# A change to a kernel

A Trainium2 kernel in raw Bass. Each change is traced through the code before it is run; then its result is given, and at the end why.

## The inputs

From the reference program:

~~~python
kernel_name = 'mk_sandwich_d4_jaxref_r4_51ba25'
~~~

The reference program's inputs, by name, type and shape:

~~~text
L0_attn_x: float32 [4, 1024, 256]
L0_attn_w_q: float32 [256, 256]
L0_attn_w_k: float32 [256, 256]
L0_attn_w_v: float32 [256, 256]
L0_attn_w_o: float32 [256, 256]
L0_ffn_W: float32 [256, 256]
L0_ffn_b: float32 [256]
L0_ffn_lora_down: float32 [4, 100]
L0_ffn_lora_up: float32 [50, 4]
L0_ffn_down_aux: float32 [100, 256]
L0_ffn_up_aux: float32 [256, 50]
L1_attn_Wq: float32 [256, 256]
L1_attn_bq: float32 [256]
L1_attn_Wk: float32 [256, 32]
L1_attn_bk: float32 [32]
L1_attn_Wv: float32 [256, 32]
L1_attn_bv: float32 [32]
L1_attn_Wo: float32 [256, 256]
L1_attn_bo: float32 [256]
L1_ffn_gate_w: float32 [256, 16]
L1_ffn_gate_b: float32 [16]
L1_ffn_shared_wg: float32 [256, 128]
L1_ffn_shared_wu: float32 [256, 128]
L1_ffn_shared_wd: float32 [128, 256]
L1_ffn_experts_wg: float32 [16, 256, 128]
L1_ffn_experts_wu: float32 [16, 256, 128]
L1_ffn_experts_wd: float32 [16, 128, 256]
L2_attn_in_proj_w: float32 [1024, 256]
L2_attn_conv_w: float32 [512, 1, 4]
L2_attn_conv_b: float32 [512]
L2_attn_x_proj_w: float32 [96, 512]
L2_attn_dt_proj_w: float32 [512, 64]
L2_attn_dt_proj_b: float32 [512]
L2_attn_A_log: float32 [512, 16]
L2_attn_D: float32 [512]
L2_attn_out_proj_w: float32 [256, 512]
L2_ffn_w1_w: float32 [1024, 256]
L2_ffn_w1_s: float32 [1024]
L2_ffn_w2_w: float32 [1024, 256]
L2_ffn_w2_s: float32 [1024]
L2_ffn_h1_w: float32 [1024, 1024]
L2_ffn_h1_s: float32 [1024]
L2_ffn_h2_w: float32 [1024, 1024]
L2_ffn_h2_s: float32 [1024]
L2_ffn_w3_w: float32 [256, 1024]
L2_ffn_w3_s: float32 [256]
L3_attn_Wq: float32 [256, 256]
L3_attn_Wk: float32 [256, 256]
L3_attn_Wv: float32 [256, 256]
L3_attn_Wo: float32 [256, 256]
L3_attn_rel_emb: float32 [32, 16]
L3_ffn_W1: float32 [1024, 256]
L3_ffn_b1: float32 [1024]
L3_ffn_W2: float32 [256, 1024]
L3_ffn_b2: float32 [256]
~~~

## The kernel

This version passes the check below. Parts that the changes do not touch are left out, as marked.

~~~python
from contextlib import ExitStack
import numpy as np
import concourse.bass as bass
from concourse import mybir
F32 = mybir.dt.float32
BF16 = mybir.dt.bfloat16
I32 = mybir.dt.int32
U32 = mybir.dt.uint32
ALU = mybir.AluOpType
ACT = mybir.ActivationFunctionType
AX = mybir.AxisListType.X
P = 128
BATCH, SEQ, D = 4, 1024, 256
TOKENS = BATCH * SEQ
TILES = TOKENS // P
KC = D // P
BT = 4
TB = BT * P
NB = TILES // BT
SEQ_TILES = SEQ // P
HEADS, HD = 16, 16
# ... lines 22 to 24 left out
REACH = 92
# ... lines 26 to 37 left out
class Chip:
    def __init__(self, nc, ctx):
        self.nc = nc
        self.x = ctx.enter_context(nc.sbuf_tensor("x", [P, TILES, D], F32))
        self.ident = ctx.enter_context(nc.sbuf_tensor("ident", [P, P], F32))
        self.identb = ctx.enter_context(nc.sbuf_tensor("identb", [P, P], BF16))
        self.ones = ctx.enter_context(nc.sbuf_tensor("ones", [P, P], F32))
        self.eps = ctx.enter_context(nc.sbuf_tensor("eps", [P, BT], F32))
# ... lines 46 to 51 stand in the diff
        self.nc, self.ctx, self.name, self.sems = nc, ctx, name, []
        ctx.callback(self.release)
    def sb(self, name, shape, dt=F32):
        return self.ctx.enter_context(self.nc.sbuf_tensor(f"{self.name}_{name}", shape, dt))
    def sem(self, name):
        self.sems.append(self.nc.alloc_semaphore(f"{self.name}_{name}"))
        return self.sems[-1]
    def kept(self, name):
        return self.nc.alloc_semaphore(f"{self.name}_{name}")
    def release(self):
        for sem in self.sems:
            self.nc.gpsimd.sem_clear(sem)
            self.nc.release_semaphore(sem)
class Norm:
    def __init__(self, chip, s, name):
        self.chip, self.nc = chip, chip.nc
# ... lines 68 to 96 left out
        self.chip = chip
        self.rows = s.sb("rows", [P, BT, D])
# ... lines 99 to 106 left out
    def __init__(self, chip, s, source=None, turned=False, head=None):
        self.chip, self.nc, self.source, self.spread = chip, chip.nc, source, turned
        self.head, self.ahead = head, int(head is not None)
        self.rows = s.sb("pre_rows", [P, BT, D])
# ... lines 111 to 139 left out
        rows = self.head.rows if self.by_head(n) else self.rows
# ... lines 141 to 153 left out
class PostNorm:
    def __init__(self, chip, s, bank, source=None, banks=()):
        self.chip, self.nc = chip, chip.nc
# ... lines 157 to 161 left out
        self.rows = s.sb("post_rows", [P, BT, D])
        self.rows_ready = s.sem("post_rows_ready")
        self.added = s.sem("added")
# ... lines 165 to 169 left out
    def apply(self, v, n, parity=0):
        wait(v, self.added, n)
        self.norm.apply(v, lambda k: self.outs[parity][:, k, :], lambda k: self.rows[:, k, :], n)\
            .then_inc(self.rows_ready, 1)
    def gpsimd(self, g, n, x=None):
        self.norm.gpsimd(g, n)
# ... lines 176 to 269 stand in the diff
                            (chip.eps, LN_EPS), (chip.mhalf, -0.5)):
                nc.gpsimd.memset(t[:], fill)
            g.drain()
            for t in (chip.ident, chip.identb):
                last = nc.gpsimd.affine_select(out=t[:], in_=t[:], compare_op=ALU.not_equal, fill=1.0,
                                               base=0, pattern=[[-1, P]], channel_multiplier=1)
            last.then_inc(ident_ready, 1)
            g.wait_ge(ident_ready, 1)
            nc.gpsimd.tensor_tensor(chip.stack_ident[:], chip.identb[:, 0:32], chip.identb[:, 32:64], ALU.add)\
# ... lines 279 to 294 stand in the diff
def projection(chip, name, weight, bias=None, source=None, lora=None, turned=False, ahead=None, head=None, following=None):
# ... lines 296 to 298 left out
    with ExitStack() as ctx:
        s = Scope(nc, ctx, name)
        w = s.sb("w", [P, KC, D])
        xt = s.sb("xt", [P, 2, KC, TB])
        post = [SplitNorm(chip, s, f"post{i}") for i in range(2)]
        post_rows = [s.sb(f"post_rows{i}", [P, BT, D]) for i in range(2)]
        outs = [chip.psum[:, i:i + 2, :].rearrange("p b (k d) -> p (b k) d", d=D) for i in (2, 4, 6)]
        loaded, weight_ready = s.sem("loaded"), s.sem("weight_ready")
        turned_in, xt_ready, projected = s.sem("turned"), s.sem("xt_ready"), s.sem("projected")
        post_ready, added = s.sem("post_rows_ready"), s.sem("added")
# ... lines 309 to 327 left out
        block = ctx.enter_context(nc.Block())
# ... lines 329 to 334 left out
        def _(sp):
            sp.dma_start(w[:], weight.rearrange("(c p) n -> p c n", p=P)).then_inc(loaded, 16)
            if bias is not None:
                sp.dma_start(b_raw[:], bass.AP(tensor=bias.tensor, offset=bias.offset, ap=[[0, PARTS], [1, D]]))\
                    .then_inc(loaded, 16)
            if lora:
                for t, a in ((ld, down_t), (la, down_aux), (lu, up_t), (lx, up_aux_t)):
                    sp.dma_start(t[:], a).then_inc(loaded, 16)
            if ahead:
                ahead.load(sp)
# ... lines 345 to 450 left out
        def _(g):
            def add(n):
                g.wait_ge(post_ready, n + 1)
                x = block_rows(n)
                nc.gpsimd.tensor_tensor(x, x, post_rows[n % 2][:], ALU.add).then_inc(added, 1)
            if bias is not None:
                nc.gpsimd.memset(b_rows[:], 0.0)
                nc.gpsimd.memset(ones[:], 1.0)
                g.drain()
                g.sem_inc(cleared, 1)
            if own_norm:
                for n in (1, 2, 3):
                    pre[n % 2].gpsimd(g, (n - 1) // 2)
            for n in range(NB):
                post[n % 2].gpsimd(g, n // 2)
                if following and n == NB - 2:
                    following.gpsimd(g)
                if n:
                    add(n - 1)
                if own_norm and n + 4 < NB:
                    pre[n % 2].gpsimd(g, (n + 3) // 2)
        @block.scalar
        def _(act):
            def copy(n):
                wait(act, turned_in, n + 1)
                wait(act, projected, n - 1)
                nc.scalar.copy(xt[:, n % 2], chip.psum[:, 0:KC, :]).then_inc(xt_ready, 1)
# ... lines 478 to 498 left out
class Stacks:
    def __init__(self, chip, s, scratch, bias=None):
        self.scratch, self.bias = scratch, bias
# ... lines 502 to 505 left out
            self.table = s.sb("table", [P, 2, SEQ + (SEQ_TILES - 1) * P])
            self.band = s.sb("band", [P, 2, 2 * (P + REACH) - 32], BF16)
            self.bias_ready = [s.sem(f"band_ready{i}") for i in range(2)]
    def load(self, sp, head, b):
# ... lines 510 to 519 left out
        if self.bias:
            far = self.bias[2]
            sp.dma_start(self.q[b][STACK + 2:STACK + 2 + FAR_ROWS, :],
                         bass.AP(tensor=far.tensor, offset=far.offset + head * SEQ_TILES * SEQ,
                                 ap=[[HEADS * SEQ_TILES * SEQ, 3], [SEQ, SEQ_TILES], [1, SEQ]])).then_inc(self.ready[b], 16)
    def load_bias(self, sp, at, parity):
        bands, table = self.bias[0], self.bias[1]
        sp.dma_start(self.table[:, parity, :],
                     bass.AP(tensor=table.tensor, offset=table.offset + at,
                             ap=[[1, P], [1, SEQ + (SEQ_TILES - 1) * P]])).then_inc(self.bias_ready[parity], 16)
        sp.dma_start(self.band[0:STACK, parity, :],
# ... lines 531 to 537 stand in the diff
        w = s.sb("w", [P, 3, KC, D])
        pre = PreNorm(chip, s)
        parts = [s.sb(f"{j}_parts", [P, 3, KC * TB], BF16) for j in "qk"]
        rest = [s.sb(f"{j}_rest", [P, KC * TB]) for j in "qk"]
        loaded = s.sem("loaded")
# ... lines 543 to 545 left out
        middle_cut, cut = [s.sem("q_middle"), s.sem("k_middle")], [s.sem("q_cut"), s.sem("k_cut")]
        stored = [s.sem("q_stored"), s.sem("k_stored")]
# ... lines 548 to 553 left out
        banks = [chip.psum[:, 2:4, :], chip.psum[:, 4:6, :]]
        v_bank = chip.psum[:, 6:8, :].rearrange("p b (k d) -> p (b k) d", d=D)
        block = ctx.enter_context(nc.Block())
        flat = lambda t: t.rearrange("p c t -> p (c t)")
        stores = 96 if rope else 32
        @block.sync
        def _(sp):
            for j, m in enumerate((wq, wk, wv)):
                sp.dma_start(w[:, j], m.rearrange("(c p) n -> p c n", p=P)).then_inc(loaded, 16)
# ... lines 563 to 568 stand in the diff
            for n in range(NB):
                for j in range(2):
                    sp.wait_ge(cut[j], n + 1)
                    rows = scratch[j, :, :, n * TB:(n + 1) * TB]
                    if rope:
                        for part in range(3):
                            for c in range(KC):
                                to = rows[part].rearrange("(h c e) t -> c h e t", c=KC, e=HD // KC)[c]
                                sp.dma_start(to, parts[j][:, part, c * TB:(c + 1) * TB]).then_inc(stored[j], 16)
                    else:
                        for c in range(KC):
                            sp.dma_start(rows[:, c * P:(c + 1) * P, :].rearrange("a p t -> p a t"),
# ... lines 581 to 587 stand in the diff
            for j in range(2):
                sp.wait_ge(stored[j], stores * NB)
        @block.tensor
        def _(pe):
            pre.tensor(pe, 0)
            pe.wait_ge(loaded, 16 * (5 if rope else 7))
            def step(n, parity):
                wait(pe, pre.xt_ready, n + 1)
                xt = pre.xt[:, parity]
                for j, done in ((0, q_done), (1, k_done)):
                    wait(pe, used[j] if rope else rested[j], n)
# ... lines 599 to 646 left out
        def _(g):
            pre.gpsimd(g, 0)
            pre.gpsimd(g, 1)
            nc.gpsimd.memset(v_sb[:, :, :, HD:HD + 1], 1.0)
            if key_rows is None:
                g.drain()
                for stack in stacks.k:
                    nc.gpsimd.memset(stack[STACK:STACK + 2, :], 1.0)
                    g.drain()
            def step(n, parity):
                if rope:
                    for j in range(2):
                        wait(g, used[j], n + 1)
                        for o, op in enumerate((ALU.subtract, ALU.add)):
                            last = nc.gpsimd.tensor_tensor(value[j][:, o, :], rest[j][:, o * TB:(o + 1) * TB],
                                                           other[j][:, o, :], op)
                        last.then_inc(rotated[j], 1)
                if not (isinstance(n, int) and n >= NB - 2):
                    pre.gpsimd(g, n + 2)
            paired(g, NB, step)
        @block.vector
        def _(v):
# ... lines 669 to 676 left out
            def keep_rest(n, j):
# ... lines 678 to 680 left out
                else:
                    last = nc.vector.scalar_tensor_tensor(out=rest[j][:], in0=flat(banks[j]),
                                                          scalar=scale if j == 0 else 1.0, in1=parts[j][:, 0],
                                                          op0=ALU.mult, op1=ALU.subtract)
                last.then_inc(rested[j], 1)
# ... lines 686 to 692 stand in the diff
            def step(n, parity):
                more = not (isinstance(n, int) and n == NB - 1)
                if more:
                    pre.apply(v, n + 1)
                v.drain()
# ... lines 698 to 703 stand in the diff
                    keep_rest(n, j)
# ... lines 705 to 707 left out
def attention_core(chip, name, stacks, v_sb, y, scale):
    nc = chip.nc
    items = HEADS * BATCH
# ... lines 711 to 718 left out
    bias = stacks.bias
# ... lines 720 to 749 left out
        block = ctx.enter_context(nc.Block())
# ... lines 751 to 796 left out
            def load_bias(head, parity):
                at = head * 2 * SEQ
                if not isinstance(head, int):
                    at, scanned, added = sp.snap(at), sp.snap(32 * head - 32), sp.snap(64 * head - 64)
                    sp.wait_ge(s1_used, scanned)
                    sp.wait_ge(s2_ready, added)
                elif head >= 2:
                    sp.wait_ge(s1_used, 32 * (head - 1))
                    sp.wait_ge(s2_ready, 64 * (head - 1))
                stacks.load_bias(sp, at, parity)
# ... lines 807 to 962 left out
        def _(act):
            def exponential(item, b, t, half):
                slot = 2 * t + half
                scores = s2[S2_BANK[slot]]
                if slot == 0:
                    wait(act, pv_done, item - 1)
                wait(act, s2_ready, item * 2 * QT + slot + 1)
                nc.scalar.activation(columns(probs[b % 2][:, t, :], half * 512, (half + 1) * 512), scores, ACT.Exp,
                                     scale=scale).then_inc(s2_used, 1)
            def step(it, m, passes):
                for slot in range(16):
                    if "2" in passes:
                        exponential(it, m, slot // 2, slot % 2)
            steps(act, step)
class TernaryWeights:
    def __init__(self, chip, s, w1, b1, w2, b2):
        self.chip, self.sources = chip, (w1, b1, w2, b2)
# ... lines 980 to 982 left out
        self.sums, self.scratch = s.sb("sums", [P, 2]), s.sb("scratch", [P, KC * self.hidden])
        self.loaded, self.summed = s.sem("loaded"), s.sem("summed")
    def sum(self, act):
        act.wait_ge(self.loaded, 64)
        for i, w in enumerate((self.wa, self.wb)):
            wait(act, self.summed, i)
            self.chip.nc.scalar.activation(self.scratch[:], w[:].rearrange("p a b -> p (a b)"), ACT.Abs,
                                           accum_out=self.sums[:, i:i + 1]).then_inc(self.summed, 1)
    def load(self, sp):
        w1, b1, w2, b2 = self.sources
        sp.dma_start(self.wa[:], w1.rearrange("(c p) n -> p c n", p=P)).then_inc(self.loaded, 16)
# ... lines 994 to 1000 stand in the diff
    HT = hidden // P
# ... lines 1002 to 1004 left out
    with ExitStack() as ctx:
# ... lines 1006 to 1011 left out
        rows = s.sb("rows", [P, BT, D])
# ... lines 1013 to 1015 left out
        pre, post = Norm(chip, s, "pre"), PostNorm(chip, s, 2)
        totals, first_ternary, ternary = s.sem("totals"), s.sem("first_ternary"), s.sem("ternary")
        b_cut, b_spread, ones_ready = s.sem("b_cut"), s.sem("b_spread"), s.sem("ones_ready")
# ... lines 1019 to 1024 stand in the diff
# ... lines 1025 to 1030 left out
        @block.sync
# ... lines 1032 to 1037 stand in the diff
                src = rows if n else head.rows
# ... lines 1039 to 1162 left out
        def _(g):
            for n in range(2):
                pre.gpsimd(g, n)
            for n in range(NB):
                if n:
                    post.gpsimd(g, n - 1)
                if n + 3 < NB:
                    pre.gpsimd(g, n + 2)
            post.gpsimd(g, NB - 1)
# ... lines 1172 to 1260 left out
        self.chip = chip
# ... lines 1262 to 1271 left out
def mixture(chip, name, gate_w, gate_b, w_up, wd, counts, ids, x_rows, y_rows, norms, following):
# ... lines 1273 to 1276 left out
    CHOICES = 2
# ... lines 1278 to 1298 left out
        hot = s.sb("hot", [P, CHOICES, experts, TILES])
        both, run = s.sb("both", [P, experts, TILES]), s.sb("run", [P, experts, TILES])
        first = s.sb("first", [P, experts, TILES])
# ... lines 1302 to 1313 left out
        rows = s.sb("rows", [P, AHEAD, D])
# ... lines 1315 to 1322 left out
        loaded, loaded_w, below_ready = s.sem("loaded"), s.sem("loaded_w"), s.sem("below_ready")
# ... lines 1324 to 1340 left out
        normed_ready, added = s.sem("normed_ready"), s.sem("added")
        block = ctx.enter_context(nc.Block())
        @block.sync
        def _(sp):
            sp.dma_start(gw[:], gate_w.rearrange("(c p) n -> p c n", p=P)).then_inc(loaded, 16)
            sp.dma_start(gb[:], gate_b.rearrange("a e -> e a")).then_inc(loaded, 16)
            sp.dma_start(count[:], bass.AP(tensor=counts.tensor, offset=0, ap=[[0, P], [1, P]])).then_inc(loaded, 16)
            sp.dma_start(ident_no[:], ids.rearrange("p (c t) -> p c t", c=CHOICES)).then_inc(loaded, 16)
            sp.dma_start(w[:], w_up).then_inc(loaded_w, 16)
            sp.dma_start(wo[:], wd.rearrange("e p n -> p e n")).then_inc(loaded_w, 16)
            for n in range(NB):
                sp.wait_ge(rows_ready, n + 1)
                sp.dma_start(x_rows[n * TB:(n + 1) * TB, :].rearrange("(t p) d -> p t d", p=P),
                             acc[:, n * BT:(n + 1) * BT, :]).then_inc(rows_stored, 16)
            sp.wait_ge(owned, 1)
            sp.dma_start(owners[:], owner_i[0:BLOCKS, :]).then_inc(owner_ready, 16)
            for b in range(BLOCKS):
                sp.wait_ge(b_out, b + 1)
                sp.dma_start(y_rows[b * P:(b + 1) * P, :], out_b[:, b % AHEAD, :]).then_inc(b_put[b % AHEAD], 16)
# ... lines 1360 to 1715 left out
class LocalStacks:
    CT = 2
    SLOTS = 6
    def __init__(self, chip, s, scratch, k_scratch, v_scratch, window, ones):
        self.scratch, self.k_scratch, self.v_scratch, self.ones = scratch, k_scratch, v_scratch, ones
# ... lines 1721 to 1744 left out
        for first, count in ((0, 3), (1, 2), (2, 1)):
# ... lines 1746 to 1770 left out
        pre = PreNorm(chip, s, head=head)
# ... lines 1772 to 1774 left out
        loaded, zeroed = s.sem("loaded"), s.sem("zeroed")
# ... lines 1776 to 1785 left out
        block = ctx.enter_context(nc.Block())
# ... lines 1787 to 1834 left out
        def _(g):
            nc.gpsimd.memset(zeros[:], 0.0).then_inc(zeroed, 1)
            pre.gpsimd(g, 0)
            pre.gpsimd(g, 1)
            def step(n, parity):
                if not (isinstance(n, int) and n >= NB - 2):
                    pre.gpsimd(g, n + 2)
            paired(g, NB, step)
# ... lines 1843 to 1920 left out
def windowed_core(chip, name, stacks, y, window):
# ... lines 1922 to 1927 left out
    CHUNKS = ITEMS * PARTS
    CT = stacks.CT
# ... lines 1930 to 1932 left out
    PAIRS = CHUNKS * CT
# ... lines 1934 to 1954 left out
        block = ctx.enter_context(nc.Block())
# ... lines 1956 to 1959 left out
        def _(sp):
            for n in range(CHUNKS):
                wait(sp, row_turned, n + 1)
                rows = q_st[n % SLOTS][STACK:STACK + 2].rearrange("a h (t q r) -> a (h t) q r", q=4, r=BLOCK)
                for q in range(4):
                    sp.dma_start(rows[:, :, q, :], nm_rows[n % 2][q * BLOCK:(q + 1) * BLOCK, :])\
                        .then_inc(row_ready[n % 2], 16)
                if n % PARTS == 0 and n + PARTS < CHUNKS:
                    stacks.load_keys(sp, n // PARTS + 1)
                if AHEAD <= n + AHEAD < CHUNKS:
                    wait(sp, s2_ready, 4 * (n + AHEAD - SLOTS + 1))
                    stacks.load_queries(sp, n + AHEAD)
                if n in (1, 5):
                    stacks.load_values(sp, 2 + n // 4)
# ... lines 1974 to 2108 left out
        def _(act):
            for unit in range(CHUNKS * 4):
                pair = unit // 2
                if unit % 2 == 0:
                    wait(act, pv_done, pair - 1)
                act.wait_ge(s2_ready, unit + 1)
                nc.scalar.activation(probs[pair % 2][:, unit % 2].rearrange("p h q -> p (h q)"), s2[unit % 2], ACT.Exp)\
                    .then_inc(s2_used, 1)
FUSED = {
# ... lines 2118 to 2150 left out
    "bc_store": 46,
# ... lines 2152 to 2161 stand in the diff
    rank = a["w_dt"].shape[0]
    TAPS = a["taps"].shape[2]
    HT = m["scales"].shape[2]
    UNITS = states * CT
    HALF = UNITS // 2
    PAIRS = UNITS // 2
    ADDS = PAIRS - CT // 2 - 1
    LAG = 3
    MAIN = 2 * HT - LAG
    AT = FUSED
    LOADS = UNITS // 2
    WR, BR, DR, CR, LB = 4, 4, 4, 4, 4
    DA, H = 4, 6
    with ExitStack() as ctx:
# ... lines 2176 to 2182 left out
        zs = s.sb("zs", [P, CT, TB])
# ... lines 2184 to 2186 left out
        bc = s.sb("bc", [P, BR, 2, TB])
        dbx, hc, ys = s.sb("dbx", [P, DR, TB]), s.sb("hc", [P, CR, TB]), s.sb("ys", [P, CT, TB])
        carry = s.sb("carry", [P, states, CT])
        rows, xt, xtl = s.sb("rows", [P, BT, D]), s.sb("xt", [P, KC, TB]), s.sb("xtl", [P, KC, TB])
# ... lines 2191 to 2196 left out
        post = ScaledNorm(chip, s, "post")
        pre_l, post_l = ScaledNorm(chip, s, "pre_l"), ScaledNorm(chip, s, "post_l")
        first_loaded, xc_cleared = s.sem("first_loaded"), s.sem("xc_cleared")
        loaded, decay_ready, decay_exp = s.sem("loaded"), s.sem("decay_ready"), s.sem("decay_exp")
# ... lines 2201 to 2207 left out
        added, added_l = s.sem("added"), s.sem("added_l")
# ... lines 2209 to 2214 left out
        da_ready, dbx_ready, h_ready, hc_ready = (s.sem(n) for n in ("da_ready", "dbx_ready", "h_ready", "hc_ready"))
        add_done, y_ready = s.sem("add_done"), s.sem("y_ready")
        bc_rows = nc.dram_tensor(f"{name}_bc_rows", (NB, 2, states, TB), F32).ap()
        banks = chip.psum
# ... lines 2219 to 2236 left out
        weights, last_user = [], []
# ... lines 2238 to 2273 left out
        def sums_to(n, k):
            if k < 0:
                return sums_to(n - 1, k + UNITS) if n else 0
            mh, r = divmod(k, HALF)
# ... lines 2278 to 2283 stand in the diff
            for t, src in ((w_in, a["w_in"].rearrange("(c p) n -> p c n", p=P)), (taps, a["taps"]),
# ... lines 2285 to 2301 left out
            def bc_load(n, i):
# ... lines 2303 to 2306 left out
                sp.dma_start(bc[:, g % BR], row).then_inc(bc_loaded[g % BR], 16)
            def bc_store(n):
# ... lines 2309 to 2314 stand in the diff
            for i in range(BR - 1):
                bc_load(0, i)
            for n in range(NB + 1):
                more = n + 1 < NB
                first = weight_at[n - 2, HT // 2 + MAIN] if n >= 2 else 0
                base = 0 if n >= 2 else LAG + 2
                for k in range(UNITS):
# ... lines 2322 to 2326 left out
                            bc_load(n + 1, i - LOADS)
# ... lines 2328 to 2338 stand in the diff
            def pair_product(n, i):
# ... lines 2340 to 2343 left out
                wait(g, h_ready, n * UNITS + 2 * i - DR + 2)
                at = 2 * i % DR
                nc.gpsimd.tensor_tensor(dbx[:, at:at + 2], u[:, 2 * mh:2 * mh + 2],
                                        bc[:, load % BR, 0].unsqueeze(1).to_broadcast([P, 2, TB]), ALU.mult)\
                    .then_inc(dbx_ready, 1)
            def pair_sum(n, i):
                mh, st = divmod(i, HALF // 2)
                if st and i < PAIRS - 1:
                    wait(g, hc_ready, n * UNITS + 2 * i + 2)
# ... lines 2353 to 2394 left out
        def _(pe):
# ... lines 2396 to 2459 left out
            def hidden(b, q):
# ... lines 2461 to 2463 left out
                for c in range(HT):
# ... lines 2465 to 2467 left out
                        moved(pe, f"hid{b}.{c}")
# ... lines 2469 to 2474 stand in the diff
            for i in range(CT):
# ... lines 2476 to 2480 left out
            for n in range(NB + 2):
# ... lines 2482 to 2504 left out
                for q in range(MAIN):
# ... lines 2506 to 2511 left out
                        project_dbl(n + 1)
# ... lines 2513 to 2518 stand in the diff
        def _(act):
            def take(group, out, kind=ACT.Copy, **scale):
                bank = full(act, group)
                nc.scalar.activation(out, banks[0:out.shape[0], bank, :], kind, **scale).then_inc(taken[bank], 1)
# ... lines 2523 to 2526 left out
            def take_x(n, i):
# ... lines 2528 to 2530 left out
                nc.scalar.activation(banks[:, bank, :], banks[:, bank, :], ACT.Identity, scale=taps[:, i, TAPS - 1:TAPS],
                                     bias=conv_b[:, i:i + 1]).then_inc(tap_done, 1)
# ... lines 2533 to 2648 left out
        def _(v):
# ... lines 2650 to 2699 left out
            def scan(n, k):
# ... lines 2701 to 2706 left out
                nc.vector.tensor_tensor_scan(out=banks[:, H + m2, :], data0=banks[:, DA + m2, :], data1=dbx[:, k % DR],
                                             initial=start, op0=ALU.mult, op1=ALU.add).then_inc(h_ready, 1)
            def times_c(n, k):
                st, mt, m2 = unit(k)
                load = n * LOADS + k // 2
                v.wait_ge(h_ready, n * UNITS + k + 1)
# ... lines 2713 to 2716 left out
                nc.vector.tensor_tensor(hc[:, k % CR] if st else ys[:, mt], banks[:, H + m2, :], bc[:, load % BR, 1],
                                        ALU.mult).then_inc(hc_ready, 1)
            def up_times_gate(b, j):
                moved(v, f"gate{b}.{j}")
                bank = full(v, f"up{b}.{j}")
# ... lines 2722 to 2727 stand in the diff
            v.wait_ge(xc_cleared, 1)
# ... lines 2729 to 2731 left out
            nc.vector.tensor_scalar(decay[:], decay[:], -1.0, None, ALU.mult)
            remainder(0, 0)
            step_size(0, 0)
            for n in range(NB + 2):
# ... lines 2736 to 2739 left out
                for k in range(UNITS):
# ... lines 2741 to 2767 left out
                            up_times_gate(b, j)
# ... lines 2769 to 2774 stand in the diff
                        remainder(n + 1, 0)
                    if k == AT["step_size"][0] and more:
                        step_size(n + 1, 0)
PHASES = ["L0_attn", "L0_ffn", "L1_attn", "L1_ffn", "L2_attn", "L2_ffn", "L3_attn", "L3_ffn"]
# ... lines 2779 to 2788 stand in the diff
            scan_norm = ScaledNorm(chip, Scope(nc, outer, "l2n"), "pre")
            with ExitStack() as early:
                first = Head(chip, Scope(nc, early, "l1h"))
                if "L0_attn" in PHASES:
                    with ExitStack() as own:
                        y = own.enter_context(nc.sbuf_tensor("l0_y", [P, TILES, D], F32))
                        with ExitStack() as inner:
# ... lines 2796 to 2802 stand in the diff
                        projection(chip, "l0f", a["l0f_w"], a["l0f_b"],
                                   lora=(a["l0f_down"], a["l0f_down_aux"], a["l0f_up"], a["l0f_up_aux"]),
                                   head=mid, following=first)
# ... lines 2806 to 2819 left out
            if "L1_ffn" in PHASES:
                x_rows = nc.dram_tensor("x_rows", (TOKENS, D), F32).ap()
                y_rows = nc.dram_tensor("y_rows", (2 * TOKENS + 16 * P, D), F32).ap()
                mixture(chip, "l1f", a["l1f_gate_w"], a["l1f_gate_b"], a["l1f_up"], a["l1f_wd"], a["counts"], a["ids"],
# ... lines 2824 to 2844 stand in the diff
# ... lines 2845 to 2855 left out
    a.update(rope_cos=np.cos(theta), rope_sin=np.sin(theta))
    a.update(l3_wq=t(i["L3_attn_Wq"]), l3_wk=t(i["L3_attn_Wk"]), l3_wv=t(i["L3_attn_Wv"]), l3_wo=t(i["L3_attn_Wo"]),
             l3_rel=np.asarray(i["L3_attn_rel_emb"]))
# ... lines 2859 to 2875 left out
    a["l3_sides"] = np.stack([token >= (tile + 1) * P + REACH, token < tile * P - REACH], axis=1).astype(mybir.dt.np(BF16))
# ... lines 2877 to 2881 left out
    HT = w1.shape[1] // P
    pairs = np.stack([w1, w2]).reshape(2, KC, P, HT // 2, 2, P).transpose(3, 2, 4, 0, 1, 5).reshape(HT // 2, P, -1)
    hidden = np.stack([h1, h2]).reshape(2, HT, P, HT, P).transpose(0, 3, 2, 1, 4).reshape(2 * HT, P, -1)
    last = w3.reshape(2, HT // 2, P, D).transpose(0, 2, 1, 3).reshape(2, P, -1)
# ... lines 2886 to 2898 left out
    far = 8 + (np.log(np.maximum(n, 1).astype(np.float32) / np.float32(8)) / np.float32(np.log(16.0))
               * np.float32(8)).astype(np.int32)
# ... lines 2901 to 2912 left out
~~~

## The check

Each version is built for the chip and then run in the instruction-level simulator with its race detector on. The run must end, and the outputs must be finite and agree with the reference within bounds. A version can fail by a data race, a semaphore race, a deadlock, NaN or inf, wrong values, a read of memory that it has not written, or a refusal by the build. The simulator fills memory that was never written with NaN and refuses most reads of bytes that still belong to an earlier tile.

## Change 1, to the kernel above

~~~diff
--- before.py
+++ after.py
@@ -46,6 +46,7 @@
         self.mhalf = ctx.enter_context(nc.sbuf_tensor("mhalf", [P, BT], F32))
         self.stack_ident = ctx.enter_context(nc.sbuf_tensor("stack_ident", [P, 32], BF16))
         self.tables_stored = nc.alloc_semaphore("tables_stored")
+        self.x_ready = [nc.alloc_semaphore(f"x_ready{i}") for i in range(3)]
         self.psum = ctx.enter_context(nc.psum_tensor("banks", [P, 8, 512], F32))
 class Scope:
     def __init__(self, nc, ctx, name):
@@ -176,94 +177,17 @@
         wait(g, self.rows_ready, n + 1)
         x = self.chip.x[:, bass.ds(n * BT, BT), :] if x is None else x
         self.nc.gpsimd.tensor_tensor(x, x, self.rows[:], ALU.add).then_inc(self.added, 1)
-def start(chip, x_in, rel_emb, onehot, sides_in, tables, bands, far):
+def start(chip, x_in):
     nc = chip.nc
-    buckets = rel_emb.shape[0]
     with ExitStack() as ctx:
         s = Scope(nc, ctx, "start")
-        emb, hot = s.sb("emb", [buckets, HEADS]), s.sb("hot", [buckets, 4 * SEQ])
-        emb_rows = s.sb("emb_rows", [buckets, HEADS, SEQ_TILES])
-        vals = s.sb("vals", [HEADS, 8, 512])
-        lo, hi = SEQ - P - REACH, SEQ + P + REACH
-        near_rest, near = s.sb("near_rest", [HEADS, hi - lo]), s.sb("near", [HEADS, 3, hi - lo], BF16)
-        sides = s.sb("sides", [P, 2, SEQ], BF16)
-        far_rest, far_cut, far_parts = s.sb("far_rest", [P, 2]), s.sb("far_cut", [P, 3, 2], BF16), s.sb("far_parts", [P, 3, 2])
-        side, far_rows = s.sb("side", [P, 3, SEQ], BF16), s.sb("far_rows", [P, 3, SEQ], BF16)
-        x_loaded, loaded = s.sem("x_loaded"), s.sem("loaded")
-        made, far_made, spread = s.sem("made"), s.sem("far_made"), s.sem("spread")
-        near_ready, far_ready, ident_ready = s.sem("near_ready"), s.sem("far_ready"), s.sem("ident_ready")
-        copied = [s.sem("copied0"), s.sem("copied1")]
+        ident_ready = s.sem("ident_ready")
         block = ctx.enter_context(nc.Block())
         @block.sync
         def _(sp):
-            sp.dma_start(emb[:], rel_emb).then_inc(loaded, 16)
-            sp.dma_start(hot[:], onehot).then_inc(loaded, 16)
-            sp.dma_start(sides[:], sides_in).then_inc(loaded, 16)
-            sp.dma_start(chip.x[:], x_in.rearrange("(t p) d -> p t d", p=P)).then_inc(x_loaded, 16)
-            for sem in copied:
-                sp.wait_ge(sem, 4)
-            sp.dma_start(tables.rearrange("j h i -> h j i"), vals[:].rearrange("h (j b) i -> h j (b i)", j=2))\
-                .then_inc(chip.tables_stored, 16)
-            sp.wait_ge(near_ready, 1)
-            sp.dma_start(bands[:, :, lo:hi].rearrange("a h i -> h a i"), near[:]).then_inc(chip.tables_stored, 16)
-            sp.wait_ge(far_ready, 1)
-            sp.dma_start(far.rearrange("a h t s -> (h t) a s"), far_rows[:]).then_inc(chip.tables_stored, 16)
-            sp.wait_ge(x_loaded, 16)
-            sp.wait_ge(chip.tables_stored, 48)
-        @block.tensor
-        def _(pe):
-            pe.wait_ge(loaded, 48)
-            for i in range(8):
-                nc.tensor.matmul(chip.psum[0:HEADS, i, :], emb[:], hot[:, i * 512:(i + 1) * 512],
-                                 start=True, stop=True).then_inc(made, 1)
-            pe.wait_ge(spread, 1)
-            pe.wait_ge(copied[0], 1)
-            for i, at in enumerate((0, 2 * SEQ - 2)):
-                last = nc.tensor.matmul(chip.psum[:, 0, i:i + 1], emb_rows[:].rearrange("b h t -> b (h t)"),
-                                        hot[:, at:at + 1], start=True, stop=True)
-            last.then_inc(far_made, 1)
-        @block.scalar
-        def _(act):
-            for i in range(1, 8, 2):
-                act.wait_ge(made, i + 1)
-                nc.scalar.copy(vals[:, i, :], chip.psum[0:HEADS, i, :]).then_inc(copied[1], 1)
-        @block.vector
-        def _(v):
-            v.wait_ge(loaded, 48)
-            nc.vector.tensor_copy(emb_rows[:], emb[:].unsqueeze(2).to_broadcast([buckets, HEADS, SEQ_TILES]))\
-                .then_inc(spread, 1)
-            for i in range(0, 8, 2):
-                v.wait_ge(made, i + 1)
-                nc.vector.tensor_copy(vals[:, i, :], chip.psum[0:HEADS, i, :]).then_inc(copied[0], 1)
-                if i == 4:
-                    v.wait_ge(copied[1], 1)
-                    v.drain()
-                    middle = vals[:].rearrange("h b i -> h (b i)")[:, lo:hi]
-                    nc.vector.tensor_copy(near[:, 0], middle)
-                    v.drain()
-                    nc.vector.tensor_tensor(near_rest[:], middle, near[:, 0], ALU.subtract)
-                    v.drain()
-                    nc.vector.tensor_copy(near[:, 1], near_rest[:])
-                    v.drain()
-                    nc.vector.tensor_tensor(near[:, 2], near_rest[:], near[:, 1], ALU.subtract).then_inc(near_ready, 1)
-            v.wait_ge(far_made, 1)
-            nc.vector.tensor_copy(far_cut[:, 0], chip.psum[:, 0, 0:2])
-            v.drain()
-            nc.vector.tensor_tensor(far_rest[:], chip.psum[:, 0, 0:2], far_cut[:, 0], ALU.subtract)
-            v.drain()
-            nc.vector.tensor_copy(far_cut[:, 1], far_rest[:])
-            v.drain()
-            nc.vector.tensor_tensor(far_cut[:, 2], far_rest[:], far_cut[:, 1], ALU.subtract)
-            v.drain()
-            nc.vector.tensor_copy(far_parts[:], far_cut[:])
-            v.drain()
-            for i in range(3):
-                nc.vector.tensor_scalar(side[:, i], sides[:, 0], far_parts[:, i, 0:1], None, ALU.mult)
-            v.drain()
-            for i in range(3):
-                last = nc.vector.scalar_tensor_tensor(out=far_rows[:, i], in0=sides[:, 1], scalar=far_parts[:, i, 1:2],
-                                                      in1=side[:, i], op0=ALU.mult, op1=ALU.add)
-            last.then_inc(far_ready, 1)
+            for n in range(2):
+                sp.dma_start(chip.x[:, n * BT:(n + 1) * BT, :],
+                             x_in[n * TB:(n + 1) * TB].rearrange("(t p) d -> p t d", p=P)).then_inc(chip.x_ready[n], 16)
         @block.gpsimd
         def _(g):
             for t, fill in ((chip.ident, 0.0), (chip.identb, 0.0), (chip.ones, 1.0),
@@ -279,16 +203,6 @@
                 .then_inc(ident_ready, 1)
             g.wait_ge(ident_ready, 2)
             nc.gpsimd.tensor_tensor(chip.stack_ident[:], chip.stack_ident[:], chip.identb[:, 64:96], ALU.add)
-def store_tokens(chip, x_out):
-    nc = chip.nc
-    with ExitStack() as ctx:
-        s = Scope(nc, ctx, "end")
-        stored = s.sem("stored")
-        block = ctx.enter_context(nc.Block())
-        @block.sync
-        def _(sp):
-            sp.dma_start(x_out.rearrange("(t p) d -> p t d", p=P), chip.x[:]).then_inc(stored, 16)
-            sp.wait_ge(stored, 16)
 def repeated(row, times):
     width = row.shape[1]
     return bass.AP(tensor=row.tensor, offset=row.offset, ap=[[width, 1], [0, times], [1, width]])
@@ -531,7 +445,8 @@
                      bass.AP(tensor=bands.tensor, offset=bands.offset + SEQ - P - REACH + at,
                              ap=[[HEADS * 2 * SEQ, 3], [1, 32], [1, 2 * (P + REACH) - 32]]))\
             .then_inc(self.bias_ready[parity], 16)
-def attention_inputs(chip, name, wq, wk, wv, scratch, v_sb, stacks, rope=None, scale=1.0, key_rows=None):
+def attention_inputs(chip, name, wq, wk, wv, scratch, v_sb, stacks, rope=None, scale=1.0, key_rows=None,
+                     x_in=None):
     nc = chip.nc
     with ExitStack() as ctx:
         s = Scope(nc, ctx, name)
@@ -563,6 +478,9 @@
             if rope:
                 sp.dma_start(cos[:], rope[0]).then_inc(loaded, 16)
                 sp.dma_start(sin[:], rope[1]).then_inc(loaded, 16)
+            if x_in is not None:
+                sp.dma_start(chip.x[:, 2 * BT:, :], x_in[2 * TB:].rearrange("(t p) d -> p t d", p=P))\
+                    .then_inc(chip.x_ready[2], 16)
             if key_rows is not None:
                 for stack in stacks.k:
                     sp.dma_start(stack[STACK:STACK + 2 + FAR_ROWS, :], key_rows).then_inc(loaded, 16)
@@ -581,7 +499,7 @@
                                          parts[j][:, :, c * TB:(c + 1) * TB]).then_inc(stored[j], 16)
                 if n == NB - 2:
                     if stacks.bias:
-                        sp.wait_ge(chip.tables_stored, 48)
+                        sp.wait_ge(chip.tables_stored, 112)
                         for head in range(2):
                             stacks.load_bias(sp, head * 2 * SEQ, head)
                     stacks.load(sp, 0, 0)
@@ -686,7 +604,11 @@
             def low(n, j):
                 wait(v, middle_cut[j], n + 1)
                 nc.vector.tensor_tensor(parts[j][:, 2], rest[j][:], parts[j][:, 1], ALU.subtract).then_inc(cut[j], 1)
+            if x_in is not None:
+                v.wait_ge(chip.x_ready[0], 16)
             pre.vector(v, 0)
+            if x_in is not None:
+                v.wait_ge(chip.x_ready[1], 16)
             pre.statistics(v, 1)
             if rope:
                 v.wait_ge(loaded, 80)
@@ -698,6 +620,8 @@
                 if rope:
                     multiply(n, parity, 0)
                     multiply(n, parity, 1)
+                if x_in is not None and isinstance(n, int) and n == 0:
+                    v.wait_ge(chip.x_ready[2], 16)
                 if not (isinstance(n, int) and n >= NB - 2):
                     pre.statistics(v, n + 2)
                 for j in range(2):
@@ -994,7 +918,7 @@
         sp.dma_start(self.wb[:], w2.rearrange("(c p) n -> p c n", p=P)).then_inc(self.loaded, 16)
         sp.dma_start(self.bias1[:], b1).then_inc(self.loaded, 16)
         sp.dma_start(self.bias2[:], b2).then_inc(self.loaded, 16)
-def ternary_mlp(chip, name, weights, head):
+def ternary_mlp(chip, name, weights, head, x_out):
     nc = chip.nc
     wa, wb, bias1, bias2, loaded = weights.wa, weights.wb, weights.bias1, weights.bias2, weights.loaded
     hidden = weights.hidden
@@ -1019,6 +943,7 @@
         rows_ready, turned = s.sem("rows_ready"), s.sem("turned")
         x_high, x_rested, x_middle, x_cut = s.sem("x_high"), s.sem("x_rested"), s.sem("x_middle"), s.sem("x_cut")
         hid_ready, hid_used, projected = s.sem("hid_ready"), s.sem("hid_used"), s.sem("projected")
+        stored = s.sem("stored")
         h_high, h_rested, h_middle, h_cut = s.sem("h_high"), s.sem("h_rested"), s.sem("h_middle"), s.sem("h_cut")
         turn_banks = chip.psum[:, 0:KC, :].rearrange("p c t -> p (c t)")
         block = ctx.enter_context(nc.Block())
@@ -1032,6 +957,11 @@
         def _(sp):
             sp.wait_ge(b_cut, 1)
             sp.dma_start(b_rows[:], b_parts[:]).then_inc(b_spread, 16)
+            for n in range(NB):
+                sp.wait_ge(post.added, n + 1)
+                sp.dma_start(x_out[n * TB:(n + 1) * TB].rearrange("(t p) d -> p t d", p=P),
+                             chip.x[:, n * BT:(n + 1) * BT, :]).then_inc(stored, 16)
+            sp.wait_ge(stored, 16 * NB)
         @block.tensor
         def _(pe):
             def turn(n):
@@ -2152,10 +2082,14 @@
     "bc_wait": 53,
     "turn": 0,
     "in": [1, 2, 3, 4],
+    "bias_load": 8,
+    "bias_tables": 30,
+    "bias_store": 50,
+    "bias_pe": [2, 5],
     "xp_pe": 7,
     "dt_pe": 8,
 }
-def scan_and_mlp(chip, name, a, m, pre):
+def scan_and_mlp(chip, name, a, m, pre, bias):
     nc = chip.nc
     inner, states = a["log"].shape[1] * P, a["log"].shape[2]
     CT = inner // P
@@ -2278,6 +2212,17 @@
             return n * ADDS + min(mh * (HALF // 2 - 1) + r // 2, ADDS)
         def tokens(n):
             return chip.x[:, n * BT:(n + 1) * BT, :]
+        rel_emb, onehot, sides_in, table, bands, far = bias
+        buckets = rel_emb.shape[0]
+        emb, emb_rows = zs[0:buckets, 0, 0:32], zs[0:buckets, 1, 0:P]
+        hot = bc[0:buckets].rearrange("p a b t -> p (a b t)")
+        vals, near_rest, far_rest, far_parts = hc[:, 0:2], hc[:, 2], hc[:, 3, 0:2], hc[:, 3, 8:14]
+        near, far_cut = dbx[:].bitcast(BF16)[:, 0:3, 0:TB], dbx[:].bitcast(BF16)[:, 3, 0:6]
+        sides, side, far_rows = (t[:].bitcast(BF16) for t in (ys, dt, u))
+        lo, hi = SEQ - P - REACH, SEQ + P + REACH
+        bias_loaded, spread = s.sem("bias_loaded"), s.sem("spread")
+        made, far_made = s.sem("made"), s.sem("far_made")
+        vals_ready, near_ready, far_ready = s.sem("vals_ready"), s.sem("near_ready"), s.sem("far_ready")
         block = ctx.enter_context(nc.Block())
         @block.sync
         def _(sp):
@@ -2309,6 +2254,25 @@
                 moved(sp, f"xp{n}")
                 sp.dma_start(bc_rows[n].rearrange("i s t -> (i s) t"), x_dbl[rank:rank + 2 * states, :])\
                     .then_inc(bc_stored, 16)
+            def load_bias():
+                sp.wait_ge(y_ready, 2 * NB)
+                sp.wait_ge(dbx_ready, NB * PAIRS)
+                sp.wait_ge(da_ready, NB * UNITS)
+                sp.dma_start(emb[:, 0:HEADS], rel_emb).then_inc(bias_loaded, 16)
+                sp.dma_start(hot, onehot).then_inc(bias_loaded, 16)
+                sp.dma_start(sides[:, 0:2], sides_in).then_inc(bias_loaded, 16)
+            def store_bias():
+                sp.wait_ge(vals_ready, 1)
+                for i in range(4):
+                    sp.dma_start(table[:, i * TB:(i + 1) * TB], vals[i * 32:i * 32 + HEADS, 1, :])\
+                        .then_inc(chip.tables_stored, 16)
+                sp.wait_ge(near_ready, 1)
+                for at, end, rows in ((lo, SEQ, 32), (SEQ, hi, 64)):
+                    first = at % TB
+                    sp.dma_start(bands[:, :, at:end].rearrange("a h i -> h a i"),
+                                 near[rows:rows + HEADS, :, first:first + end - at]).then_inc(chip.tables_stored, 16)
+                sp.wait_ge(far_ready, 1)
+                sp.dma_start(far.rearrange("a h t s -> (h t) a s"), far_rows[:, 0:3]).then_inc(chip.tables_stored, 16)
             weights_to(WR)
             bc_store(0)
             sp.wait_ge(bc_stored, 16)
@@ -2328,11 +2292,16 @@
                     if n and k in AT["stream"]:
                         used = max(j for j, at in enumerate(AT["stream"]) if at == k) + 1
                         weights_to(first + max(0, used + WR - base))
+                    if n == NB and k == AT["bias_load"]:
+                        load_bias()
+                    if n == NB and k == AT["bias_store"]:
+                        store_bias()
                     if k == AT["bc_store"] and more:
                         bc_store(n + 1)
                     if k == AT["bc_wait"] and more:
                         sp.wait_ge(bc_stored, 16 * (n + 2))
             weights_to(len(weights))
+            sp.wait_ge(chip.tables_stored, 112)
         @block.gpsimd
         def _(g):
             nc.gpsimd.memset(xc[:, :, 0:TAPS - 1], 0.0).then_inc(xc_cleared, 1)
@@ -2469,6 +2438,19 @@
                     last = nc.tensor.matmul(banks[:, bank, :], w[:, c * P:(c + 1) * P], src[:, c, :],
                                             start=(c == 0), stop=(c == HT - 1))
                 last.then_inc(filled[bank], 1)
+            def bias_values():
+                pe.wait_ge(bias_loaded, 48)
+                for j in range(2):
+                    for i in range(4):
+                        at = (4 * j + i) * TB
+                        last = nc.tensor.matmul(banks[i * 32:(i + 1) * 32, DA + j, :], emb, hot[:, at:at + TB],
+                                                start=True, stop=True)
+                    last.then_inc(made, 1)
+            def far_values():
+                pe.wait_ge(spread, 1)
+                for i, at in enumerate((0, 2 * SEQ - 2)):
+                    last = nc.tensor.matmul(banks[:, H, i:i + 1], emb_rows, hot[:, at:at + 1], start=True, stop=True)
+                last.then_inc(far_made, 1)
             for c in range(KC):
                 turn_rows(0, c)
             pe.wait_ge(first_loaded, 16 * 3)
@@ -2513,6 +2495,10 @@
                     if q == AT["dt_pe"] and more:
                         for i in (0, 1):
                             project_dt(n + 1, i)
+                    if n == NB and q == AT["bias_pe"][0]:
+                        bias_values()
+                    if n == NB and q == AT["bias_pe"][1]:
+                        far_values()
                     if 0 <= b < NB:
                         hidden(b, q)
         @block.scalar
@@ -2722,6 +2708,42 @@
                 nc.vector.scalar_tensor_tensor(out=ha[:, j, :], in0=banks[:, bank, :], scalar=sc[:, 1, j:j + 1],
                                                in1=gate[:, j % 2, :], op0=ALU.mult, op1=ALU.mult)\
                     .then_inc(taken[bank], 1)
+            def bias_tables():
+                v.wait_ge(bias_loaded, 48)
+                nc.vector.tensor_copy(emb_rows.rearrange("b (h t) -> b h t", t=SEQ_TILES),
+                                      emb[:, 0:HEADS].unsqueeze(2).to_broadcast([buckets, HEADS, SEQ_TILES]))\
+                    .then_inc(spread, 1)
+                for j in range(2):
+                    v.wait_ge(made, j + 1)
+                    last = nc.vector.tensor_copy(vals[:, j], banks[:, DA + j, :])
+                last.then_inc(vals_ready, 1)
+                v.drain()
+                nc.vector.tensor_copy(near[:, 0], vals[:, 0])
+                v.drain()
+                nc.vector.tensor_tensor(near_rest, vals[:, 0], near[:, 0], ALU.subtract)
+                v.drain()
+                nc.vector.tensor_copy(near[:, 1], near_rest)
+                v.drain()
+                nc.vector.tensor_tensor(near[:, 2], near_rest, near[:, 1], ALU.subtract).then_inc(near_ready, 1)
+                parts, cut = (t.rearrange("p (a b) -> p a b", a=3) for t in (far_parts, far_cut))
+                v.wait_ge(far_made, 1)
+                nc.vector.tensor_copy(cut[:, 0], banks[:, H, 0:2])
+                v.drain()
+                nc.vector.tensor_tensor(far_rest, banks[:, H, 0:2], cut[:, 0], ALU.subtract)
+                v.drain()
+                nc.vector.tensor_copy(cut[:, 1], far_rest)
+                v.drain()
+                nc.vector.tensor_tensor(cut[:, 2], far_rest, cut[:, 1], ALU.subtract)
+                v.drain()
+                nc.vector.tensor_copy(far_parts, far_cut)
+                v.drain()
+                for i in range(3):
+                    nc.vector.tensor_scalar(side[:, i], sides[:, 0], parts[:, i, 0:1], None, ALU.mult)
+                v.drain()
+                for i in range(3):
+                    last = nc.vector.scalar_tensor_tensor(out=far_rows[:, i], in0=sides[:, 1], scalar=parts[:, i, 1:2],
+                                                          in1=side[:, i], op0=ALU.mult, op1=ALU.add)
+                last.then_inc(far_ready, 1)
             v.wait_ge(loaded, 16 * 8)
             nc.vector.tensor_scalar(decay[:], decay[:], 80.0, None, ALU.min).then_inc(decay_ready, 1)
             v.wait_ge(first_loaded, 16 * 3)
@@ -2769,6 +2791,8 @@
                     for i in range(CT):
                         if k == AT["conv"][i] and more:
                             convolve(n + 1, i)
+                    if n == NB and k == AT["bias_tables"]:
+                        bias_tables()
                     if k == AT["gated"][0] and n < NB:
                         gated(n, 0)
                     if k == AT["remainder"][0] and more:
@@ -2779,10 +2803,10 @@
 def build(nc, a, out):
     with ExitStack() as ctx:
         chip = Chip(nc, ctx)
-        tables = nc.dram_tensor("bias_tables", (2, HEADS, 2 * SEQ), F32).ap()
+        table = nc.dram_tensor("bias_table", (HEADS, 2 * SEQ), F32).ap()
         bands = nc.dram_tensor("band_tables", (3, HEADS, 2 * SEQ), BF16).ap()
         far = nc.dram_tensor("far_rows", (3, HEADS, SEQ_TILES, SEQ), BF16).ap()
-        start(chip, a["x"], a["l3_rel"], a["onehot"], a["l3_sides"], tables, bands, far)
+        start(chip, a["x"])
         scratch = nc.dram_tensor("qk_parts", (2, 3, D, TOKENS), BF16).ap()
         with ExitStack() as outer:
             firsts = FirstNorms(chip, Scope(nc, outer, "l1n"))
@@ -2796,7 +2820,7 @@
                             v_sb = inner.enter_context(nc.sbuf_tensor("l0_v", [P, TILES, HEADS, HD + 1], F32))
                             stacks = Stacks(chip, Scope(nc, inner, "l0s"), scratch)
                             attention_inputs(chip, "l0q", a["l0_wq"], a["l0_wk"], a["l0_wv"], scratch, v_sb, stacks,
-                                             rope=(a["rope_cos"], a["rope_sin"]))
+                                             rope=(a["rope_cos"], a["rope_sin"]), x_in=a["x"])
                             attention_core(chip, "l0s", stacks, v_sb, y, HD ** -0.5)
                         mid = Head(chip, Scope(nc, own, "l0h"))
                         projection(chip, "l0o", a["l0_wo"], source=y, turned=True, following=mid)
@@ -2824,21 +2848,21 @@
                         x_rows, y_rows, firsts.norms, scan_norm)
             if "L2_attn" in PHASES:
                 scan_and_mlp(chip, "l2", {n[4:]: v for n, v in a.items() if n.startswith("l2s_")},
-                             {n[4:]: v for n, v in a.items() if n.startswith("l2f_")}, scan_norm)
+                             {n[4:]: v for n, v in a.items() if n.startswith("l2f_")}, scan_norm,
+                             (a["l3_rel"], a["onehot"], a["l3_sides"], table, bands, far))
         if "L3_attn" in PHASES:
             with ExitStack() as own:
                 y = own.enter_context(nc.sbuf_tensor("l3_y", [P, TILES, D], F32))
                 with ExitStack() as inner:
                     v_sb = inner.enter_context(nc.sbuf_tensor("l3_v", [P, TILES, HEADS, HD + 1], F32))
-                    stacks = Stacks(chip, Scope(nc, inner, "l3s"), scratch, (bands, tables[1], far))
+                    stacks = Stacks(chip, Scope(nc, inner, "l3s"), scratch, (bands, table, far))
                     attention_inputs(chip, "l3q", a["l3_wq"], a["l3_wk"], a["l3_wv"], scratch, v_sb, stacks,
                                      scale=HD ** -0.5, key_rows=a["l3_key_rows"])
                     attention_core(chip, "l3s", stacks, v_sb, y, 1.0)
                 weights = TernaryWeights(chip, Scope(nc, own, "l3w"), a["l3f_w1"], a["l3f_b1"], a["l3f_w2"], a["l3f_b2"])
                 last = Head(chip, Scope(nc, own, "l3h"))
                 projection(chip, "l3o", a["l3_wo"], source=y, turned=True, ahead=weights, following=last)
-                ternary_mlp(chip, "l3f", weights, last)
-        store_tokens(chip, out)
+                ternary_mlp(chip, "l3f", weights, last, out)
 def layout(i):
     t = lambda m: np.ascontiguousarray(np.asarray(m).T)
     row = lambda m: np.ascontiguousarray(np.asarray(m).reshape(1, -1))
~~~

### Trace

1. Hunks in order.
 - Chip: three `x_ready` semaphores, not scoped.
 - `start`: the bias tables leave; x is loaded as tiles 0-3 and 4-7 by two DMAs. `store_tokens` leaves.
 - `attention_inputs`: `x_in`, a third DMA for tiles 8-31, three Vector waits; the `tables_stored` wait goes from 48 to 112.
 - `ternary_mlp`: SP stores x per block, using `post.added` and `stored`.
 - `FUSED` and `scan_and_mlp`: bias buffers are views of `zs`, `bc`, `hc`, `dbx`, `ys`, `dt`, `u`; PSUM banks 4, 5 and 6; seven semaphores; SP, PE and Vector parts at n == NB.
 - `build`: one `table` of (HEADS, 2*SEQ), new arguments, no final store.

2. Sizes of x pieces. BT = 4 and TB = 512. The start DMAs cover tiles 0:4 and 4:8, rows 0:1024. `chip.x[:, 2 * BT:, :]` covers tiles 8:32 from row 1024. All 32 tiles are written once. Each semaphore gets 16 from one DMA, and each wait asks for 16, so no mixing of increments arises.

3. First reads of x. Does Vector read before the data? `v.wait_ge(chip.x_ready[0], 16)` precedes `pre.vector(v, 0)`; `x_ready[1]` precedes `statistics(v, 1)`. At n = 0 the step runs `pre.apply(v, 1)`, still block 1, then waits for `x_ready[2]` and runs `statistics(v, 2)`. Later blocks 3 to 7 are covered by the same third DMA.
 The guard is `isinstance(n, int) and n == 0`. If `paired` gave a register at the first trip the wait would vanish. Its body is left out. Printed guards such as `n >= NB - 2` show that some trips are integers; the first trip is not settled by the printed lines. SP issues the third DMA before its first wait on `cut`, so Vector's wait can be met.

4. Later writers of x. The residual adds in `projection` follow the attention, which follows Vector's waits. The removed `x_loaded` wait is therefore replaced. The removed blocks' `tables_stored` wait moves to the consumer and to the end of the scan block.

5. Final store. `post.gpsimd(g, n)` adds into x and increments `added` by 1. SP waits for n + 1, stores tiles 4n to 4n+3, and ends with `stored` at 16 * 8 = 128. The last block: `post.gpsimd(g, NB - 1)` gives `added` = 8. The next add writes the next block, so no overlap with the outgoing DMA. Closed.

6. Count of `tables_stored`. Four table DMAs, two band DMAs and one far DMA make 7 * 16 = 112. Both waits use the full sum. Closed.

7. Table geometry. `hot` is `bc[0:buckets]` flattened: 4 * 2 * 512 = 4096 columns, equal to 4 * SEQ. In `bias_values`, j = 0, i = 0..3 reads columns 0, 512, 1024, 1536 and writes partitions 32i of bank 4; j = 1 starts at 2048 and writes bank 5. The old `tables[1]` was blocks 4 to 7, now `vals[i * 32:i * 32 + HEADS, 1, :]`. Matches.
 Bands: lo = 804, hi = 1244. The first part is rows 32, first = 292, length 220, up to 512. The second is rows 64, first = 0, length 220. Block 1 holds columns 512 to 1023 and block 2 starts at 1024. Matches.

8. Matmul operands. `emb` is 32 columns, of which 16 are loaded. Columns 16 to 31 hold the earlier `zs` values, written in the last blocks and finite by their use. They give rows 16 to 31 of each quadrant, never stored. All 128 partitions of banks 4 and 5 are written before Vector copies them. Each group is one matmul with `start=True` and its own quadrant; the Trainium skill's PSUM page puts the zero region at bank and quadrant, so they are independent. In bank 6 two single matmuls use columns 0 and 1; clearing bits does not clear data.

9. Views. `dbx` as BF16 is [P, 4, 1024]; `near` takes rows 0:3, `far_cut` row 3. `hc` holds vals in 0:2, near_rest in 2, far_rest and far_parts in row 3 columns 0:2 and 8:14. No overlap. `sides`, `side` and `far_rows` use rows 0:2, 0:3 and 0:3 of separate buffers, each 1024 wide. Rows 0:3 in BF16 need three F32 rows of 512, available if CT is 4 as `ys` has CT rows; the exact number comes from the inputs.

10. Do old readers still hold these buffers? `load_bias` waits `y_ready` >= 16, `dbx_ready` >= NB * PAIRS and `da_ready` >= NB * UNITS. The second is the end of all GpSimd reads of `u` and `bc` in `pair_product`; the third ends the decay exponentials that may read `dt`. Scans and `times_c` run on Vector, where bias writes to `dbx`, `hc`, `dt` and `u` come later in queue order and behind `bias_loaded`. GpSimd's sums over `hc` and `ys` precede gating, if `y_ready` is the gating's count.
 The sensitive one is `ys` and `zs`: if gating writes in place, PE may still read there. The body of `gated` and PE's output projection are left out, so nothing printed shows that overlap.

11. PSUM. PE writes banks 4 and 5 only after `bias_loaded`, thus after all scans that read DA. Bank 6 comes after `spread`, which Vector gives after its last use of H. Vector's copies follow `made`, then `far_made`. No two engines meet in a bank.

12. Vector chain. Every dependent pair has `v.drain()` between; the two loops over i are split by a drain. `vals_ready` hangs on the second copy, later on the same in-order engine. `near_ready` is on the last piece. `far_rest` has one PSUM and one SBUF input. Legal.

13. Deadlock. SP at k = 8 loads; PE at q = 2 waits for it; Vector at k = 30 gives `spread`; PE at q = 5 needs it; SP at k = 50 waits for Vector. The order is load, values, spread, far values, store. A cycle would arise, for one, if SP before k = 8 wanted weights freed after q = 2, or Vector before k = 30 wanted a group after q = 5. The stream positions are left out.

14. Weighing. No printed line yields a fault. The riskiest new access is the DMA into `ys` and `zs`, closed by `sp.wait_ge(y_ready, 2 * NB)` as far as the lines show. A data race there is the leading residual, then a deadlock from slot timing. The forecast is a pass.

Verdict before the run: it passes the check (chance of passing: 71 in 100).

### Result

The version passed the check. It also gave the right result on a Trainium2 chip.

## Why change 1 passed

A near version failed with a data race:

~~~text
RaceCondition: Single-core race (core 0)
READ(l2_hc) without proper synchronization with prior op WRITE(l2_hc) which is DVE instruction #4126, but this READ is only synchronized with DVE instructions through #4124.
Prior Instruction I-35851 : DVE TensorCopy wait:S[l2_made]>=1 out=[dt.float32@l2_hc_set:[[2048, 128], [1, 512]]] in=[dt.float32@banks_set+2048:[[4096, 128], [1, 512]]] 
Current Instruction I-35854 : DVE TensorCopy out=[dt.bfloat16@l2_dbx_set:[[4096, 128], [1, 512]]] in=[dt.float32@l2_hc_set:[[2048, 128], [1, 512]]] 
~~~

From that version to this one:

~~~diff
--- before.py
+++ after.py
@@ -2718,4 +2718,5 @@
                     last = nc.vector.tensor_copy(vals[:, j], banks[:, DA + j, :])
                 last.then_inc(vals_ready, 1)
+                v.drain()
                 nc.vector.tensor_copy(near[:, 0], vals[:, 0])
                 v.drain()
~~~

The place where the near version broke is inside `bias_tables`. Vector writes `vals[:, 0]`, which is `hc[:, 0]`, from bank 4, then `vals[:, 1]` from bank 5, and then reads `vals[:, 0]` for `near[:, 0]`. The `vals_ready` increment only informs SP. The `v.drain()` after it orders the Vector read.

The near version lacks that line. Its message names I-35851, the copy that waits for `l2_made` >= 1 and writes `l2_hc`, and I-35854, the bfloat16 copy into `l2_dbx` that reads `l2_hc`. The read was synchronized only through DVE #4124, while the write is #4126. The rule comes from the message: program order on Vector does not order a read after a write for this checker.

The Trainium skill's VectorE page agrees that a same-engine read-after-write needs more than the automatic pipeline flush. It also reports that one intervening Vector op removed the staleness it measured. Here the `vals[:, 1]` copy intervenes, so page and message differ for this pair; the near version on a chip is not run.

Elsewhere, `load_bias` waits for `y_ready`, `dbx_ready` and `da_ready` before its DMAs overwrite `zs`, `bc` and `ys`, and the `tables_stored` waits ask for all 7 * 16 = 112.

The trace in hindsight. The forecast was right. Step 12 decided it: it found `v.drain()` between every dependent Vector pair, though it did not single out the one after `vals_ready`; step 14 put the main risk at `ys` and `zs` instead.

Step 4 is false in "wait moves to the consumer": the consumer already waited for 48, and the change raises that to 112.

Step 10 rested on the left-out bodies of `gated` and the output projection, step 3 on `paired`, step 9 on the value of CT, and step 13 on the stream positions. Step 11's claim that all scans had ended also depends on left-out users of `y_ready`. The pass settles these doubts for the checker, and the chip run gave the right result.

To carry over. When table work is moved into reused buffers on Vector, check each value that Vector writes and then reads itself for a drain or a wait between; an increment meant for another engine does not order Vector's own read for the checker.
